# A change to a kernel

A Trainium2 kernel in raw Bass. Each change is traced through the code before it is run; then its result is given, and at the end why.

## The inputs

From the reference program:

~~~python
kernel_name = 'mk_macaron_d2_jaxref_r8_595ff7'
~~~

The reference program's inputs, by name, type and shape:

~~~text
L0_attn_x: float32 [4, 1024, 128]
L0_attn_Wq: float32 [128, 128]
L0_attn_Wk: float32 [128, 128]
L0_attn_Wv: float32 [128, 128]
L0_attn_Wo: float32 [128, 128]
L0_attn_norm_w: float32 [128]
L0_ffn_Wg: float32 [128, 8]
L0_ffn_W1: float32 [8, 128, 256]
L0_ffn_W2: float32 [8, 256, 128]
L1_attn_key_in: float32 [256, 4, 128]
L1_attn_value_in: float32 [256, 4, 128]
L1_attn_ln_g: float32 [128]
L1_attn_ln_b: float32 [128]
L1_attn_Wu: float32 [256, 128]
L1_attn_bu: float32 [256]
L1_attn_Wv: float32 [256, 128]
L1_attn_bv: float32 [256]
L1_attn_Wb: float32 [128, 128]
L1_attn_bb: float32 [128]
L1_attn_qqw: float32 [128]
L1_attn_qqb: float32 [128]
L1_attn_qkw: float32 [128]
L1_attn_qkb: float32 [128]
L1_attn_lqw: float32 [128]
L1_attn_lqb: float32 [128]
L1_attn_lkw: float32 [128]
L1_attn_lkb: float32 [128]
L1_attn_Wo: float32 [128, 256]
L1_attn_bo: float32 [128]
L1_attn_w_rel: float32 [127]
L1_ffn_Wr: float32 [8, 128]
L1_ffn_W1: float32 [8, 128, 512]
L1_ffn_b1: float32 [8, 512]
L1_ffn_W2: float32 [8, 512, 128]
L1_ffn_b2: float32 [8, 128]
~~~

## The kernel

This version passes the check below. Parts that the changes do not touch are left out, as marked.

~~~python
from contextlib import ExitStack
import concourse.bass as bass
from concourse import mybir
F32 = mybir.dt.float32
BF16 = mybir.dt.bfloat16
F16 = mybir.dt.float16
I32 = mybir.dt.int32
ALU = mybir.AluOpType
ACT = mybir.ActivationFunctionType
AX = mybir.AxisListType.X
ds = bass.ds
P = 128
# ... lines 13 to 19 stand in the diff
C_RANK = C_SAMEEXP + 64
C_RESET = 520
C_END = C_RESET + 256
def program(nc, d, out):
    B, L, D = d["x"].shape
    T = B * L
    NT = T // P
    NS = T // NMAX
    TPS = NMAX // P
    F0 = d["w1_0"].shape[2]
    F1 = d["w1_1"].shape[2]
    FC0, FC1 = F0 // P, F1 // P
    CAP = T // E
    EH = d["wuT"].shape[1]
    assert D == P and NT * E == 256 and EH == 2 * P and B == 4
    ctx = ExitStack()
    with ctx:
        def sb(name, shape, dt=F32):
            return ctx.enter_context(nc.sbuf_tensor(name, shape, dt))
        def sem(name):
            return ctx.enter_context(nc.semaphore(name))
        def sems(stage, *names):
            return {n: sem(f"{stage}_{n}") for n in names}
        class Signals(dict):
            def at(self, name, count):
                return self[name], self.base[name] + count
        kinds = {}
        def layer_sems(kind, totals):
            have = kinds.setdefault(kind, {})
            s = Signals()
            s.base = {}
            for n, total in totals.items():
                if n not in have:
                    have[n] = [sem(f"{kind}_{n}"), 0]
                s[n], s.base[n] = have[n]
                have[n][1] += total
            return s
        bank = [ctx.enter_context(nc.psum_tensor(f"bank{i}", [P, NMAX], F32)) for i in range(8)]
        x = sb("x", [P, NT, P])
        xn = sb("xn", [P, NT, P])
        turned = sb("turned", [P, 8192])
        xnT = turned[:, 0:4096]
        xh = turned[:, 4096:6144].bitcast(BF16)
        xl = turned[:, 6144:8192].bitcast(BF16)
        arena = sb("arena", [P, 11520])
# ... lines 65 to 71 stand in the diff
        reset = consts[:, C_RESET:C_RESET + NT * E]
        ones_bf = sb("ones_bf", [P, P], BF16)
        ones_f = sb("ones_f", [P, P])
        eps = sb("eps", [P, 16])
        credit = sb("credit", [P, 32])
        w1h0, w1l0 = (sb(f"w1{h}0", [P, E, F0], BF16) for h in "hl")
        w2h0, w2l0 = (sb(f"w2{h}0", [P, E, FC0, P], BF16) for h in "hl")
        w1h1, w1l1 = (sb(f"w1{h}1", [P, E, F1], BF16) for h in "hl")
        w2h1, w2l1 = (sb(f"w2{h}1", [P, E, FC1, P], BF16) for h in "hl")
        wr0 = sb("wr0", [P, E])
        wr1 = sb("wr1", [P, E])
        BR = 96
        BW = 2 * P + 2 * EH
        brows = sb("brows", [BR, BW], BF16)
        b2rows, borow, uvrows = (brows[:, a:b] for a, b in ((0, P), (P, 2 * P), (2 * P, BW)))
        selector_i = sb("selector", [BR, E * P], mybir.dt.uint16)
        b1T = sb("b1T", [P, E * FC1])
        selector = selector_i[:].bitcast(BF16)
        wqT, wkT, wvT, woT = (sb(n, [P, P]) for n in ("wqT_s", "wkT_s", "wvT_s", "woT_s"))
        wvh, wvl = sb("wvh", [P, P], BF16), sb("wvl", [P, P], BF16)
        normw = sb("normw", [P, 1])
        woTn = woT
        wuv = arena[:, 9344:9344 + 2 * EH]
        wuvh, wuvl = sb("wuvh", [P, 2 * EH], BF16), sb("wuvl", [P, 2 * EH], BF16)
        wbT = sb("wbT_s", [P, P])
        wo1 = sb("wo1", [P, EH // P, P])
        cols = sb("cols", [P, 8])
# ... lines 99 to 121 left out
        ALIGN = {1: P, 2: W}
# ... lines 123 to 147 left out
        ld = sems("load", "consts", "w0", "w2", "w1", "w1b", "consts2", "gla", "gau", "rows")
        pr = sems("prep", "pool", "w0h", "w0l", "w1h", "w1l", "gla", "gau", "gau_mm", "rows")
# ... lines 150 to 154 left out
        def load_sync(sp):
# ... lines 156 to 158 left out
            sp.dma_start(consts[:], d["consts"]).then_inc(ld["consts"], 16)
            sp.dma_start(wr0[:], d["wg"]).then_inc(ld["consts"], 16)
# ... lines 161 to 169 left out
            for t, n in ((wqT, "wqT"), (wkT, "wkT"), (wvT, "wvT"), (woT, "woT"), (normw, "norm_w")):
                sp.dma_start(t[:], d[n]).then_inc(ld["gla"], 16)
            for t, n in ((wuv[:, 0:EH], "wvT1"), (wuv[:, EH:2 * EH], "wuT"), (wbT[:], "wbT"), (cols[:, 0:7], "cols"),
# ... lines 173 to 187 left out
        def split_high(act):
            for st, hi, lo, (q, v) in splits:
                act.wait_ge(ld[q], v)
                for i in range(PIECES):
                    o = slice(SPLIT * i, SPLIT * (i + 1))
                    nc.scalar.activation(hi[:, o], st[:, o], ACT.Copy).then_inc(pr["w1h"], 1)
        def split_low(dve, which):
            st, hi, lo, loads = splits[which]
            for i in range(PIECES):
                o = slice(SPLIT * i, SPLIT * (i + 1))
                dve.wait_ge(pr["w1h"], PIECES * which + i + 1)
                nc.vector.tensor_tensor(lo[:, o], st[:, o], hi[:, o], ALU.subtract).then_inc(pr["w1l"], 1)
        def rows_pool(pool):
# ... lines 201 to 215 left out
            done(nc.gpsimd.tensor_tensor(f, f, a, ALU.subtract))
            done(nc.gpsimd.tensor_copy(b, f))
            done(nc.gpsimd.tensor_tensor(f, f, b, ALU.subtract))
# ... lines 219 to 225 left out
        S_NEG, S_VAL, S_T, S_Y, S_B, S_RS, S_NB = 3, 4, 6, 8, 10, 12, 14
# ... lines 227 to 235 left out
        def moments(dve, q, n, view, twice=False, last=None):
# ... lines 237 to 246 left out
            K = 2 if twice else 1
            done(nc.vector.tensor_tensor(one(0), st(1), st(4), ALU.add), False)
            done(nc.vector.tensor_tensor(one(1), st(1), st(4), ALU.subtract), False)
# ... lines 250 to 266 left out
        def layernorm(src, dst, groups, source_ready=(), halves=False):
            s = layer_sems("ln", dict(stat=NT, chain=len(groups) * MOMENTS[1], scal=len(groups), norm=NT, turned=NS,
# ... lines 269 to 272 left out
            s.update(src=src, dst=dst, groups=[(a, b) for a, b in zip(at, at[1:])], ready=source_ready, halves=halves)
# ... lines 274 to 277 left out
        def moments_by_steps(dve, s, g):
            a, b = s["groups"][g]
            q, n = s.at("chain", g * MOMENTS[1])
# ... lines 281 to 291 left out
            done(nc.vector.tensor_tensor(one(1), st(1), st(4), ALU.subtract))
# ... lines 293 to 326 left out
        def some_steps(chain):
            for _ in range(4):
                next(chain, None)
        def finish_steps(chain):
            for _ in chain:
                pass
        def ln_moments(dve, s, g):
            a, b = s["groups"][g]
            q, base = s.at("chain", g * MOMENTS[1])
# ... lines 336 to 338 left out
        def ln_halves(dve, s, blocks):
            for i in blocks:
                o = slice(NMAX * i, NMAX * (i + 1))
                dve.wait_ge(*s.at("copied", i + 1))
                dve.wait_ge(*s.at("high", i + 1))
                nc.vector.tensor_tensor(xl[:, o], xnT[:, o], xh[:, o], ALU.subtract).then_inc(s["low"], 1)
                yield
        def ln_rows(dve, s, blocks):
            for i in blocks:
                tiles = slice(TPS * i, TPS * (i + 1))
                dve.wait_ge(*s.at("high", i + 1))
                nc.vector.tensor_tensor(xhl[:, tiles, P:2 * P], s["dst"][:, tiles], xhl[:, tiles, 0:P], ALU.subtract)\
                    .then_inc(s["low"], 1)
                yield
        def ln_tensor(pe, s, after):
            for i in range(NS):
                pe.wait_ge(*s.at("norm", TPS * (i + 1)))
                if i >= 2:
                    pe.wait_ge(*s.at("high" if s["halves"] else "copied", i - 1))
                for j in range(TPS):
                    last = nc.tensor.transpose(bank[i % 2][:, P * j:P * (j + 1)], s["dst"][:, TPS * i + j, :], ident)
# ... lines 360 to 363 left out
        def ln_logits(pe, s, router):
            def logits(i):
                pe.wait_ge(*s.at("copied", i + 1))
                for t in range(TPS * i, TPS * (i + 1)):
# ... lines 368 to 371 left out
        def ln_scalar(act, s, after=None):
            def norms(i):
                for g, (a, b) in enumerate(s["groups"]):
                    if a <= TPS * i < b:
                        act.wait_ge(*s.at("scal", g + 1))
                for t in range(TPS * i, TPS * (i + 1)):
                    nc.scalar.activation(s["dst"][:, t, :], s["src"][:, t, :], ACT.Identity,
                                         bias=nwt[:, S_NB, t:t + 1], scale=nwt[:, S_RS, t:t + 1]).then_inc(s["norm"], 1)
            def evict(i):
                o = slice(NMAX * i, NMAX * (i + 1))
# ... lines 382 to 385 left out
                if s["rows"]:
                    tiles = slice(TPS * i, TPS * (i + 1))
                    act.wait_ge(*s.at("norm", TPS * (i + 1)))
# ... lines 389 to 392 left out
            following = [a // TPS for a, b in s["groups"]] if s["halves"] or s["rows"] else []
# ... lines 394 to 411 left out
        def over_e(a):
            return a.unsqueeze(2).to_broadcast([P, NT, E])
        def over_t(a):
            return a.unsqueeze(1).to_broadcast([P, NT, E])
# ... lines 416 to 445 left out
        def moe(stage, ln, index, FC, w1, w2, wr, bias, top2, order, lg=None):
            K, n = (2 if top2 else 1), SLOT_TILES[2 if top2 else 1]
            s = layer_sems("moe", dict(logits=1, exp=1, ptT=2 - K, count=(2 - K) * (SEARCH + 1), thr=2 - K,
                                       prefix=3 - K, placed=3, cols=2 - K, xrow=16 * B,
                                       xhi=(2 - K) * (n // 2), onehot=2 * K,
                                       inv=2 * K, idx=1, half=(K - 1) * NT, turned=n // 2, up=n // 2, gelu=n // 2 * bias, comb=NT,
# ... lines 452 to 455 left out
            s.update(ln=ln, FC=FC, w1=w1, w2=w2, wr=wr, bias=bias, top2=top2, index=index, order=order, K=K, tiles=n)
# ... lines 457 to 596 left out
        def moe_scalar(act, s, meanwhile=None):
            FC = s["FC"]
# ... lines 599 to 608 left out
            def plain(t, k):
                waits(t)
                for i in range(FC // 2):
                    o = slice(NMAX * i, NMAX * (i + 1))
# ... lines 613 to 615 left out
            def biased(t, k, e):
                waits(t)
                for u in range(FC):
                    o = slice(W * u, W * u + W)
# ... lines 620 to 623 left out
                nc.scalar.activation(s["hh"][:, k % 4], s["h32"][:, k % 2], ACT.Copy).then_inc(s["act"], 1)
# ... lines 625 to 643 left out
        def moe_vector(dve, s, early=None, late=None):
            FC, chain, K, tiles = s["FC"], s["route"], s["K"], s["tiles"]
            n = 0
            def done(ins):
                nonlocal n
                n += 1
                ins.then_inc(chain, 1)
                dve.wait_ge(chain, n)
# ... lines 652 to 659 left out
            def shifted():
                done(nc.vector.tensor_tensor(v3(R_B), lg, over_e(small[:, 0, :]), ALU.subtract))
# ... lines 662 to 677 left out
            else:
# ... lines 679 to 682 left out
                done(nc.vector.reciprocal(small[:, 2, :], small[:, 1, :]))
# ... lines 684 to 692 left out
                nc.vector.tensor_copy(pT, bank[7][:, 0:256]).then_inc(s["cols"], 1)
                dve.wait_ge(*s.at("cols", 1))
                mark["counts"] = []
                for i in range(SEARCH):
# ... lines 697 to 699 left out
                    last.then_inc(chain, 1)
                    mark["counts"].append(n + 1)
                    nc.vector.tensor_tensor(i32(grid), i32(cand).unsqueeze(1).to_broadcast([P, 4, 4]),
                                            i32(bits[i % 2]).unsqueeze(2).to_broadcast([P, 4, 4]), ALU.bitwise_or)\
                        .then_inc(chain, 1)
                    nc.vector.tensor_scalar(i32(bits[1 - i % 2]), i32(bits[i % 2]), 2, None, ALU.logical_shift_right).then_inc(chain, 1)
                    n += 3
                    dve.wait_ge(chain, n)
                    dve.wait_ge(*s.at("count", i + 1))
                    done(nc.vector.scalar_tensor_tensor(kept, bank[7][:, 256:260].unsqueeze(1).to_broadcast([P, 4, 4]),
# ... lines 710 to 718 left out
                done(nc.vector.tensor_copy(thr_in[:], goal[0:E].unsqueeze(2).to_broadcast([E, 2, P])))
# ... lines 720 to 726 left out
                done(nc.vector.tensor_tensor(rt[:, R_W, :].rearrange("p (e t) -> p e t", e=E), eqb.rearrange("p (e t) -> p e t", e=E),
                                             bank[7][:, 260 + E:260 + 2 * E].unsqueeze(2).to_broadcast([P, E, NT]), ALU.mult))
# ... lines 729 to 742 left out
            A = ALIGN[K]
            done(nc.vector.tensor_scalar(raw, bank[7][:, TOTAL:TOTAL + E], (A - 1) / 2, 1.0 / A, ALU.add, ALU.mult))
            done(nc.vector.tensor_scalar(before, bank[7][:, WITHIN:WITHIN + E], -1.0, None, ALU.add))
            done(nc.vector.tensor_scalar(whole, raw, ROUND, ROUND, ALU.add, ALU.subtract))
            done(nc.vector.tensor_tensor_scan(upto, ones_f[:, 0:E], whole, 0.0, ALU.mult, ALU.add))
            done(nc.vector.scalar_tensor_tensor(raw, whole, -float(A), before, ALU.mult, ALU.add))
            done(nc.vector.scalar_tensor_tensor(base, upto, float(A), raw, ALU.mult, ALU.add))
            done(nc.vector.tensor_tensor(rt[:, R_C, :].rearrange("p (e t) -> p e t", e=E), inc.rearrange("p (e t) -> p e t", e=E),
                                         base.unsqueeze(2).to_broadcast([P, E, NT]), ALU.add))
            picks = [rt[:, R_K1, :], rt[:, R_D, :]] if K == 2 else [eqb]
            for k, pick in enumerate(picks):
# ... lines 754 to 756 left out
            done(nc.vector.tensor_scalar(end, upto, float(A), None, ALU.mult))
            slot = small[:, 1:1 + K, :]
            done(nc.vector.tensor_scalar(slot_a[:, 0:K], slot, 0.5 - P / 2, 1.0 / P, ALU.add, ALU.mult))
            done(nc.vector.tensor_scalar(slot_hi[:, 0:K], slot_a[:, 0:K], ROUND, ROUND, ALU.add, ALU.subtract))
            done(nc.vector.scalar_tensor_tensor(slot_lo[:, 0:K], slot_hi[:, 0:K], -float(P), slot, ALU.mult, ALU.add))
            dve.wait_ge(ld["consts2"], 64)
            for q in range(2 * K):
                k, part = q // 2, slice(PART * (q % 2), PART * (q % 2) + PART)
# ... lines 765 to 767 left out
                nc.vector.tensor_tensor(lo_hot[q % 2], iota, lo.to_broadcast([P, P, PART]), ALU.is_equal)
                done(nc.vector.tensor_tensor(hi_hot[:, 0:tiles], iota[:, 0:tiles], hi.to_broadcast([P, tiles, PART]),
                                             ALU.is_equal))
                done(nc.vector.tensor_tensor(hi_tok[q % 2][:, 0:tiles], hi_hot[:, 0:tiles],
                                             token_no[:, part].unsqueeze(1).to_broadcast([P, tiles, PART]), ALU.mult))
                nc.vector.memset(srch[:, 23:24], 0.0).then_inc(s["onehot"], 1)
            pairs = s["pairs"]
            done(nc.vector.tensor_tensor(tcmp, starts[:, 2 if K == 1 else 0].unsqueeze(2).to_broadcast([1, UNITS, E]),
                                         end[0:1].unsqueeze(1).to_broadcast([1, UNITS, E]), ALU.is_ge))
# ... lines 777 to 788 left out
            else:
# ... lines 790 to 792 left out
                done(nc.vector.reciprocal(small[:, 5, :], small[:, 0, :]))
# ... lines 794 to 796 left out
            def copy_turned(t, k):
# ... lines 798 to 800 left out
                if K == 1:
# ... lines 802 to 804 left out
                    nc.vector.tensor_tensor(xT[:, W:2 * W], ps, xT[:, 0:W], ALU.subtract).then_inc(s["xT"], 1)
# ... lines 806 to 808 left out
            def low(t, k):
                r = k % 2
                dve.wait_ge(*s.at("act", t + 1 + RING))
                nc.vector.tensor_tensor(s["hl16"][:, k % 4], s["h32"][:, r], s["hh"][:, k % 4], ALU.subtract)\
# ... lines 813 to 842 left out
        def combine(dve, s, quad, next_stats, chain=iter(())):
            K, tiles = s["K"], s["order"][QUAD * quad:QUAD * (quad + 1)]
            gates = [small[:, 3, :], small[:, 4, :]]
            for k in range(K):
                for i, t in enumerate(tiles):
                    at = QUAD * (K * quad + k) + i
                    dve.wait_ge(brought[at % TOK], BROUGHT[s["index"]] + 16 * (at // TOK + 1))
                    if k:
                        dve.wait_ge(*s.at("half", QUAD * quad + i + 1))
                    nc.vector.scalar_tensor_tensor(x[:, t, :], ytok[:, at % TOK], gates[k][:, t:t + 1], x[:, t, :],
                                                   ALU.mult, ALU.add).then_inc(s["comb" if k == K - 1 else "half"], 1)
                    if K == 1:
                        some_steps(chain)
                        dve.wait_ge(*s.at("comb", QUAD * quad + i + 1))
                        next_stats([t])
            if K == 2 and next_stats is not None:
                for i, t in enumerate(tiles):
                    dve.wait_ge(*s.at("comb", QUAD * quad + i + 1))
                    next_stats([t])
        def combine_all(dve, s, next_ln=None):
# ... lines 863 to 868 left out
            blocks = lambda g: halves(dve, next_ln, range(groups[g][0] // TPS, groups[g][1] // TPS))
# ... lines 870 to 874 left out
            def behind():
                for g, (a, b) in enumerate(groups[:-1]):
# ... lines 877 to 881 left out
            chain = behind()
            for quad in range(NT // QUAD):
                combine(dve, s, quad, count, chain)
            finish_steps(chain)
            lows = blocks(len(groups) - 3)
            for step, _ in enumerate(moments_by_steps(dve, next_ln, len(groups) - 1)):
# ... lines 888 to 892 left out
        def rows_sync(sp, s):
            rows = s["xdram"].rearrange("(t p) c -> p t c", p=P)
            for g in range(B):
                tiles = slice(GROUP * g, GROUP * (g + 1))
# ... lines 897 to 917 left out
                for j in range(tiles_of(s["K"], t)):
                    tile = 2 * t + j
                    nc.gpsimd.indirect_dma_start(
                        out=s["xs"][:, 2 * (t % BODY) + j], out_offset=None, in_=s["xdram"],
                        in_offset=bass.IndirectOffsetOnAxis(ap=token[:, tile:tile + 1], axis=0))\
                        .then_inc(gathered[t % BODY], 16)
            if meanwhile is not None:
                meanwhile(pool)
            for r in range(YRING):
                pool.wait_ge(ystored[r], YSTORED[r][s["index"] + 1])
        def moe_bring_all(pool, s):
            for quad in range(NT // QUAD):
                moe_bring(pool, s, quad)
        def moe_bring(pool, s, quad):
            K = s["K"]
            for k in range(K):
                for i, t in enumerate(s["order"][QUAD * quad:QUAD * (quad + 1)]):
                    at = QUAD * (K * quad + k) + i
                    if K == 1 and at >= QUAD and i == 0:
                        pool.wait_ge(brought[(at - 1) % TOK], BROUGHT[s["index"]] + 16 * ((at - 1) // TOK + 1))
                    if at >= TOK:
                        pool.wait_ge(*s.at("comb" if k == K - 1 else "half", QUAD * (quad - TOK // (QUAD * K)) + i + 1))
                    nc.gpsimd.indirect_dma_start(
                        out=ytok[:, at % TOK], out_offset=None, in_=s["ydram"],
                        in_offset=bass.IndirectOffsetOnAxis(ap=slot_i[:, k, t:t + 1], axis=0))\
# ... lines 943 to 949 stand in the diff
        ga["f"] = arena[:, 4096:5120].rearrange("p (k n) -> p k n", k=2)
        ga["a"] = arena[:, 5120:6144].rearrange("p (k n) -> p k n", k=2)
# ... lines 952 to 963 stand in the diff
                pe.wait_ge(*ln.at("copied", i + 1))
                pe.wait_ge(gl["qcopied"], i + 1)
                if i == 0:
                    pe.wait_ge(ld["gla"], LD_GLA)
                nc.tensor.matmul(bank[2 + i % 2][:], wqT[:], xnT[:, NMAX * i:NMAX * (i + 1)], start=True, stop=True)\
                    .then_inc(gl["q"], 1)
            return queries
        def gla_tensor(pe, ln):
            pe.wait_ge(*ln.at("high", NS))
            pe.wait_ge(*ln.at("low", NS))
            pe.wait_ge(pr["gla"], 4)
            A, KV, O, DS, Y, FB = (bank[0], bank[1]), (bank[2], bank[3]), bank[4], bank[5], bank[6], bank[7]
            pe.wait_ge(gl["qcopied"], NS + 2)
            def keys(half):
                pe.wait_ge(gl["fused"], half + 1)
                nc.tensor.matmul(FB[:], wkT[:], xnT[:, ds(NMAX * half, NMAX)], start=True, stop=True).then_inc(gl["f"], 1)
            def batch(b, last):
                def stage1(i):
                    n, k, c = CH * b + i, i // TPS, slice(P * (i % TPS), P * (i % TPS) + P)
                    tok = ds(2 * NMAX * b + P * i, P)
                    kv = KV[i % 2]
                    pe.wait_ge(gl["act1"], n + 1)
# ... lines 986 to 992 stand in the diff
                        .then_inc(gl["st1"], 1)
                def stage2(i):
# ... lines 995 to 1009 stand in the diff
                    pe.wait_ge(gl["ycopied"], n + 1)
                    nc.tensor.matmul(Y[:, 0:P], ga["oT"][:, i % 2], woTn[:], start=True, stop=True)
                    nc.tensor.matmul(Y[:, P + i:P + i + 1], ga["sq"][:, i % 2], ones_f[:, 0:1], start=True, stop=True)\
                        .then_inc(gl["y"], 1)
                for i in range(CH + 2):
                    if i < CH:
                        stage1(i)
                    if 1 <= i <= CH:
# ... lines 1018 to 1024 stand in the diff
            with pe.Fori(0, B - 1) as b:
                batch(b, False)
            batch(B - 1, True)
        def gla_queries_scalar(act):
            def queries(i):
                act.wait_ge(gl["q"], i + 1)
                nc.scalar.activation(ga["qT"][:, NMAX * i:NMAX * (i + 1)], bank[2 + i % 2][:], ACT.Silu)\
                    .then_inc(gl["qcopied"], 1)
            return queries
        def gla_scalar(act, ln):
# ... lines 1035 to 1045 stand in the diff
                    act.wait_ge(gl["st2"], n + 1)
                    nc.scalar.activation(ga["ktv"][:, i % 2], bank[2 + i % 2][:, 0:2 * P].rearrange("p (a f) -> p a f", a=2),
                                         ACT.Copy).then_inc(gl["act1"], 1)
                def copy2(i):
                    n = CH * b + i
                    act.wait_ge(gl["st2"], n + 3)
                    act.wait_ge(gl["y"], n + 1)
                    nc.scalar.activation(ga["oT"][:, i % 2], bank[4][:, 0:P], ACT.Copy)
                    nc.scalar.activation(ga["sq"][:, i % 2], bank[4][:, 0:P], ACT.Square).then_inc(gl["act2"], 1)
                def copy3(i):
                    n = CH * b + i
                    act.wait_ge(gl["y"], n + 3)
                    copy = nc.scalar.activation(gy[:, ds(n, 1), :], bank[6][:, 0:P].unsqueeze(1), ACT.Copy)
                    if i == CH - 1:
# ... lines 1060 to 1072 stand in the diff
            with act.Fori(0, B - 1) as b:
                batch(b, False)
# ... lines 1075 to 1099 stand in the diff
            for ap in (ga["zero"], ga["am"]):
                last = nc.vector.memset(ap, 0.0)
            last.then_inc(pr["gla"], 1)
            dve.wait_ge(ld["gla"], LD_GLA)
            nc.vector.tensor_copy(wvh[:], wvT[:]).then_inc(pr["gla"], 1)
# ... lines 1105 to 1157 stand in the diff
            ms, rs = nwt[:, S_VAL, :], nwt[:, S_RS, :]
            n = 0
            def done(ins):
                nonlocal n
                n += 1
                ins.then_inc(gl["rs"], 1)
                dve.wait_ge(gl["rs"], n)
            dve.wait_ge(gl["ycopied"], NT + 1)
            done(nc.vector.tensor_scalar(ms, ga["ss"][:], 1.0 / P, 1e-6, ALU.mult, ALU.add))
            newton(done, ms, *(nwt[:, i, :] for i in (S_T, S_Y, S_B)), rs)
            chain = iter(())
            for g, (a, b) in enumerate(next_ln["groups"]):
                for t in range(a, b):
                    nc.vector.scalar_tensor_tensor(x[:, t, :], gy[:, t, :], rs[:, t:t + 1], x[:, t, :], ALU.mult, ALU.add)\
                        .then_inc(gl["add"], 1)
                    next(chain, None)
                for t in range(a, b):
                    dve.wait_ge(gl["add"], t + 1)
                    ln_stats(next_ln, [t])
                    next(chain, None)
                finish_steps(chain)
                chain = moments_by_steps(dve, next_ln, g)
            finish_steps(chain)
        NJ = L // P
        au = sems("gau", "stat", "chain", "scal", "norm", "moved", "turned", "copied", "high", "low", "b", "bs", "uvp", "uv",
                  "qkp", "qkc", "dve", "z", "zt", "ztc", "o", "add", "rb", "sel", "rows")
        l6 = sems("logits6", "stat", "scal", "norm", "turned", "copied", "lg", "lgc", "hl", "xrow0", "xrow1")
# ... lines 1185 to 1196 left out
        def gau_pool(pool):
            pool.wait_ge(ld["gau"], LD_GAU)
            for n in range(B):
                for i in range(2):
                    nc.gpsimd.tensor_scalar(rotqk[:, n, P * i:P * i + P], rot[:, n, :], cols[:, 3 + i:4 + i], 0.0,
# ... lines 1202 to 1205 left out
            nc.gpsimd.tensor_tensor(wuvl[:], wuv, wuvh[:], ALU.subtract).then_inc(pr["gau"], 1)
        def gau_select(pool):
            nc.gpsimd.memset(rot_sel, 0.0).then_inc(au["sel"], 1)
            pool.wait_ge(au["sel"], 1)
            for i in range(2):
                nc.gpsimd.tensor_copy(rot_sel[:, i].rearrange("p (q f) -> p q f", q=3)[:, :, 0],
                                      cols[:, 5 + i:6 + i].to_broadcast([P, 3])).then_inc(au["sel"], 1)
        def gau_rows(pool):
# ... lines 1214 to 1224 left out
            done(nc.gpsimd.tensor_tensor(rot_f, rot_f, rot_hi, ALU.subtract))
            done(nc.gpsimd.tensor_copy(rot_hi, rot_f))
            done(nc.gpsimd.tensor_copy(rot_rows[32:64], rot_hi[32:64]))
            done(nc.gpsimd.tensor_tensor(rot_f, rot_f, rot_hi, ALU.subtract))
# ... lines 1229 to 1237 left out
        def gau_scalar_bias(act):
            act.wait_ge(au["rb"], 1)
            for i in range(2):
                nc.scalar.activation(rot_f[:, NMAX * i:NMAX * (i + 1)], bank[2 + i][0:BR, :], ACT.Copy).then_inc(au["rb"], 1)
        def rows6_pool(pool, j):
# ... lines 1243 to 1248 left out
            nc.gpsimd.tensor_tensor(x6hl[:, j % 2, :, P:2 * P], x6, x6hl[:, j % 2, :, 0:P], ALU.subtract)\
# ... lines 1250 to 1262 left out
        def gau_tensor(pe, router):
# ... lines 1264 to 1270 left out
            def values(j):
                pe.wait_ge(au["low"], j + 1)
                for n in range(B):
                    at = B * j + n
                    ps = bank[1 + n % 2][:]
                    tok = slice(P * j + L * n, P * j + L * n + P)
# ... lines 1277 to 1279 left out
                    nc.tensor.matmul(ps, xh[:, tok], wuvh[:], start=False, stop=False)
                    nc.tensor.matmul(ps, xl[:, tok], wuvh[:], start=False, stop=False)
                    nc.tensor.matmul(ps, xh[:, tok], wuvl[:], start=False, stop=True).then_inc(au["uvp"], 1)
# ... lines 1283 to 1308 left out
            def turn6(j):
# ... lines 1310 to 1316 left out
                for n, t in enumerate(step_tiles(j)):
                    last = nc.tensor.transpose(bank[0][:, P * n:P * n + P], xn[:, t, :], ident)
                last.then_inc(l6["turned"], 1)
            def outputs(j):
# ... lines 1321 to 1323 left out
                nc.tensor.matmul(bank[7][:].rearrange("p (n f) -> p n f", n=B), ones_bf[0:BR, 0:P],
                                 borow.unsqueeze(1).to_broadcast([BR, B, P]), start=True, stop=False)
# ... lines 1326 to 1350 left out
        def gau_scalar(act):
            warm(act, ACT.Silu)
            def base(j):
                act.wait_ge(au["b"], j + 1)
                nc.scalar.activation(bs[:, j % 2], bank[0][:], ACT.Silu, bias=cols[:, 2:3]).then_inc(au["bs"], 1)
            def norms(j):
# ... lines 1357 to 1359 left out
                for n, t in enumerate(step_tiles(j)):
                    nc.scalar.activation(x2n[:, j % 2, n], x[:, t, :], ACT.Identity, bias=nwt[:, S_NB + 1, t:t + 1],
                                         scale=nwt[:, S_RS + 1, t:t + 1]).then_inc(au["norm"], 1)
                act.wait_ge(au["norm"], B * (j + 1))
                for n, t in enumerate(step_tiles(j)):
                    nc.scalar.activation(x[:, t, :], x[:, t, :], ACT.Identity, bias=nwt[:, S_NB, t:t + 1],
                                         scale=nwt[:, 0, t:t + 1]).then_inc(au["moved"], 1)
# ... lines 1367 to 1372 left out
            def turned(j):
                act.wait_ge(au["turned"], j + 1)
                ps = bank[0][:].rearrange("p (n f) -> p n f", n=B)
                for t, q in ((xnT, "copied"), (xh, "high")):
                    nc.scalar.activation(by_step(t)[:, j], ps, ACT.Identity, bias=cols[:, 1:2], scale=cols[:, 0:1])\
                        .then_inc(au[q], 1)
            def heads(j):
                for h in range(2):
                    act.wait_ge(au["qkp"], 2 * j + h + 1)
                    nc.scalar.activation(qk[:, j % 2, 2 * h:2 * h + 2], bank[3 + h][:].rearrange("p (a f) -> p a f", a=2),
                                         ACT.Copy).then_inc(au["qkc"], 1)
            def norms6(j):
                act.wait_ge(l6["scal"], j + 1)
                for t in step_tiles(j):
                    nc.scalar.activation(xn[:, t, :], x[:, t, :], ACT.Identity, bias=nwt[:, S_NB, t:t + 1],
                                         scale=nwt[:, S_RS, t:t + 1]).then_inc(l6["norm"], 1)
            def turned_z(j):
# ... lines 1390 to 1392 left out
                for h in range(2):
                    last = nc.scalar.activation(zT[:, 2 * h:2 * h + 2],
                                                bank[5 + h][:].rearrange("p (a c f) -> p a c f", a=2, c=2), ACT.Copy)
# ... lines 1396 to 1399 left out
            def logits(j):
                act.wait_ge(l6["lg"], j + 1)
                nc.scalar.activation(lg_row.rearrange("p (n j e) -> p j n e", n=B, e=E)[:, j],
                                     bank[0][:, 0:B * E].rearrange("p (n e) -> p n e", n=B), ACT.Copy).then_inc(l6["lgc"], 1)
# ... lines 1404 to 1417 left out
        def gau_vector(dve, s):
# ... lines 1419 to 1435 left out
            def low(j):
                dve.wait_ge(au["copied"], j + 1)
                dve.wait_ge(au["high"], j + 1)
                nc.vector.tensor_tensor(by_step(xl)[:, j], by_step(xnT)[:, j], by_step(xh)[:, j], ALU.subtract)\
                    .then_inc(au["low"], 1)
            def scales_and_heads(five, six, j):
# ... lines 1442 to 1448 left out
                def moved(ins):
                    nonlocal chained
                    chained += 1
                    ins.then_inc(au["chain"], 1)
                def moments_so_far():
                    dve.wait_ge(au["chain"], chained)
# ... lines 1455 to 1460 left out
                def product(n):
                    return nc.vector.tensor_tensor(junk[:, OFF[n]:OFF[n] + n + 1],
                                                   qk[:, par, n, 0:P].unsqueeze(1).to_broadcast([P, n + 1, P]),
# ... lines 1464 to 1473 left out
                def half():
# ... lines 1475 to 1483 left out
                if moving:
                    moved(nc.vector.tensor_tensor(one(0), st(1), st(4), ALU.add))
                    moved(nc.vector.tensor_tensor(one(1), st(1), st(4), ALU.subtract))
# ... lines 1487 to 1523 left out
                if moving:
                    half()
# ... lines 1526 to 1542 left out
                if moving:
                    half()
# ... lines 1545 to 1558 left out
                if moving:
                    half()
# ... lines 1561 to 1627 left out
        def _(pool):
# ... lines 1629 to 1631 left out
            pool.wait_ge(ld["consts"], 32)
# ... lines 1633 to 1638 left out
            nc.gpsimd.tensor_tensor(w1l0[:], st_w1_0, w1h0[:], ALU.subtract).then_inc(pr["w0l"], 1)
            nc.gpsimd.tensor_tensor(w2l0[:], st_w2_0, w2h0[:], ALU.subtract).then_inc(pr["w0l"], 1)
# ... lines 1641 to 1680 left out
            gau_scalar_bias(act)
            moe_scalar(act, moe3)
            act.wait_ge(ld["gau"], LD_GAU)
            gau_scalar(act)
            moe_scalar(act, moe6)
        @block.tensor
        def _(pe):
            pe.wait_ge(ld["consts"], 32)
            moe_tensor(pe, moe0, [(pr["w0l"], 2)])
            ln_tensor(pe, ln1, gla_queries(pe, ln1))
            gla_tensor(pe, ln1)
            moe_tensor(pe, moe2)
            pe.wait_ge(pr["w1l"], 2 * PIECES)
            pe.wait_ge(ld["w1"], LD_W1)
            pe.wait_ge(pr["rows"], ROWS_DONE)
            moe_tensor(pe, moe3, [(au["rb"], 3)], biases=True)
            gau_tensor(pe, wr1[:])
            moe_tensor(pe, moe6)
def kernel(**inputs):
    import numpy as np
    import concourse.bacc as bacc
    from concourse.bass_utils import run_bass_kernel_spmd as run
    a = {k: np.asarray(v) for k, v in inputs.items()}
    c = np.ascontiguousarray
    f = np.float32
# ... lines 1706 to 1712 stand in the diff
    consts[:, C_SAMEEXP:C_SAMEEXP + P // 2] = bits(k[:, None] % E == k[None, :] % E).view(f)
    consts[:, C_RANK:C_RANK + E] = (E - np.arange(E)).astype(f)[None]
    consts[:, C_RESET:C_RESET + 256] = (np.arange(256) % 32 != 0).astype(f)[None]
    half = P // 2
    inv = (f(10000.0) ** (-np.arange(half, dtype=f) / f(half))).astype(f)
    rot = np.zeros((P, 4, P), f)
    i = np.arange(half)
    for n in range(4):
        ang = (f(n) * inv).astype(f)
        s, co = np.sin(ang).astype(f), np.cos(ang).astype(f)
        rot[i, n, i] = co
        rot[i + half, n, i] = -s
        rot[i + half, n, i + half] = co
        rot[i, n, i + half] = s
    T = a['L0_attn_x'].shape[0] * a['L0_attn_x'].shape[1]
    NT = T // P
    PART = NT // 2
    tokens = P * np.arange(NT)[None] + k[:, None] - T // 2
    iotas = np.concatenate([np.broadcast_to(np.repeat(k, PART), (P, P * PART)), tokens], 1)
    iotas = np.ascontiguousarray(iotas.astype(np.float16)).view(np.uint16)
    uv = np.concatenate([a['L1_attn_bv'], a['L1_attn_bu']])
    tail = np.concatenate([a['L1_attn_bo'], uv])
    brows = np.concatenate([a['L1_ffn_b2'], np.zeros((E, tail.shape[0]), f)], 1)
    brows[0, -tail.shape[0]:] = tail
    b1T = a['L1_ffn_b1'].reshape(E, -1, P).transpose(2, 0, 1).reshape(P, -1)
# ... lines 1738 to 1742 left out
    arrays = {
        "x": a['L0_attn_x'], "consts": consts, "wg": a['L0_ffn_Wg'], "w1_0": a['L0_ffn_W1'], "w2_0": a['L0_ffn_W2'],
# ... lines 1745 to 1748 left out
        "iotas": iotas, "starts": np.stack([2 * P * np.arange(NT + E), 8 ** (np.arange(NT + E) % 8), P * np.arange(NT + E)]).astype(f)[None],
        "wvT1": a['L1_attn_Wv'].T, "wuT": a['L1_attn_Wu'].T, "wbT": a['L1_attn_Wb'].T,
        "cols": np.stack([a['L1_attn_' + n] for n in ('ln_g', 'ln_b', 'bb', 'qqw', 'qkw', 'qqb', 'qkb')], 1),
# ... lines 1752 to 1764 left out
~~~

## The check

Each version is built for the chip and then run in the instruction-level simulator with its race detector on. The run must end, and the outputs must be finite and agree with the reference within bounds. A version can fail by a data race, a semaphore race, a deadlock, NaN or inf, wrong values, a read of memory that it has not written, or a refusal by the build. The simulator fills memory that was never written with NaN and refuses most reads of bytes that still belong to an earlier tile.

## Change 1, to the kernel above

~~~diff
--- before.py
+++ after.py
@@ -13,7 +13,7 @@
 E = 8
 NMAX = 512
 C_IDENT = 0
-C_NEGMASK = 128
+C_CAUSAL = 128
 C_STRICT = 256
 C_BACK = C_STRICT + 64
 C_SAMEEXP = C_BACK + 64
@@ -65,7 +65,7 @@
         consts = sb("consts", [P, C_END])
         ident = consts[:, C_IDENT:C_IDENT + P]
         ident_bf = sb("ident_bf", [P, P], BF16)
-        negmask = consts[:, C_NEGMASK:C_NEGMASK + P]
+        causal = consts[:, C_CAUSAL:C_CAUSAL + P]
         strict, back = (consts[:, i:i + P // 2].bitcast(BF16) for i in (C_STRICT, C_BACK))
         same_expert = consts[:, C_SAMEEXP:C_SAMEEXP + P // 2].bitcast(BF16)
         rank_w = consts[:, C_RANK:C_RANK + E]
@@ -943,7 +943,7 @@
                         .then_inc(brought[at % TOK], 16)
         CH = NT // B
         HALF = P // 2
-        gl = sems("gla", "q", "qcopied", "f", "fused", "a", "products", "inverses", "chain", "update", "dve", "scaled",
+        gl = sems("gla", "q", "qcopied", "f", "fused", "a", "products", "inverses", "ends", "chain", "update", "pre", "scaled",
                   "kv", "st1", "act1", "am", "st2", "state", "act2", "y", "ycopied", "rs", "add")
         ga = {}
         ga["qT"] = arena[:, 0:4096]
@@ -952,12 +952,15 @@
         ga["c"] = arena[:, 6144:7168].rearrange("p (k n) -> p k n", k=2)
         ga["r"] = arena[:, 7168:8192].rearrange("p (k n) -> p k n", k=2)
         ga["k"] = arena[:, 8192:9216].rearrange("p (k n) -> p k n", k=2)
-        for i, n in enumerate(("kt", "v", "am", "oT", "sq", "S", "tmp")):
+        for i, n in enumerate(("kt", "v", "am", "oT", "sq", "S", "pre")):
             o = 9216 + 256 * i
             ga[n] = arena[:, o:o + 256].rearrange("p (k n) -> p k n", k=2)
         ga["ktv"] = arena[:, 9216:9728].rearrange("p (a k n) -> p k a n", a=2, k=2)
         ga["zero"] = arena[:, 11008:11136]
         ga["ss"] = sb("gla_ss", [P, NT])
+        ga["ends"] = sb("gla_ends", [P, CH])
+        UPD = CH - 1
+        PAIR = 2 * P
         gy = xn
         def gla_queries(pe, ln):
             def queries(i):
@@ -986,7 +989,7 @@
                     nc.tensor.matmul(kv[:, P:2 * P], xh[:, tok], wvh[:], start=True, stop=False)
                     nc.tensor.matmul(kv[:, P:2 * P], xl[:, tok], wvh[:], start=False, stop=False)
                     nc.tensor.matmul(kv[:, P:2 * P], xh[:, tok], wvl[:], start=False, stop=True)
-                    pe.wait_ge(gl["scaled"], 2 * b + k + 3)
+                    pe.wait_ge(gl["scaled"], CH // 2 * b + i // 2 + 5)
                     nc.tensor.transpose(kv[:, 0:P], ga["k"][:, k, c], ident).then_inc(gl["kv"], 1)
                     pe.wait_ge(gl["am"], n + 1)
                     nc.tensor.matmul(A[i % 2][:, 0:P], ga["k"][:, k, c], ga["qT"][:, tok], start=True, stop=True)\
@@ -995,15 +998,17 @@
                     n = CH * b + i
                     tok = ds(2 * NMAX * b + P * i, P)
                     pe.wait_ge(gl["act1"], n + 3)
-                    pe.wait_ge(gl["dve"], n + 1)
-                    nc.tensor.matmul(DS[:, 0:P], ga["kt"][:, i % 2], ga["v"][:, i % 2], start=True, stop=True)\
-                        .then_inc(gl["update"], 1)
                     pe.wait_ge(gl["am"], n + 3)
                     pe.wait_ge(gl["act2"], n + 1)
-                    nc.tensor.matmul(O[:, 0:P], ga["v"][:, i % 2], ga["am"][:, i % 2], start=True, stop=False)
-                    state = ga["S"][:, i % 2] if i > 0 else ga["zero"]
-                    pe.wait_ge(gl["state"], n + 1)
-                    nc.tensor.matmul(O[:, 0:P], state, ga["qT"][:, tok], start=False, stop=True).then_inc(gl["st2"], 1)
+                    last = nc.tensor.matmul(O[:, 0:P], ga["v"][:, i % 2], ga["am"][:, i % 2], start=True, stop=i == 0)
+                    if i > 0:
+                        pe.wait_ge(gl["state"], UPD * b + i)
+                    if i < UPD:
+                        update = nc.tensor.matmul(DS[:, 0:P], ga["kt"][:, i % 2], ga["v"][:, i % 2], start=True, stop=True)
+                        update.then_inc(gl["update"], 1)
+                    if i > 0:
+                        last = nc.tensor.matmul(O[:, 0:P], ga["S"][:, i % 2], ga["qT"][:, tok], start=False, stop=True)
+                    last.then_inc(gl["st2"], 1)
                 def stage3(i):
                     n = CH * b + i
                     pe.wait_ge(gl["act2"], n + 2)
@@ -1018,7 +1023,7 @@
                         stage2(i - 1)
                     if i >= 2:
                         stage3(i - 2)
-                    if i in (2, 6) and not last:
+                    if i in (1, 5) and not last:
                         keys(2 * b + 2 + i // 4)
             keys(0)
             keys(1)
@@ -1035,11 +1040,16 @@
             warm(act, ACT.Sigmoid)
             def decay(half, k):
                 act.wait_ge(gl["f"], half + 1)
-                act.wait_ge(gl["scaled"], half + 1)
+                act.wait_ge(gl["scaled"], 2 * half + 2)
                 nc.scalar.activation(ga["f"][:, k], bank[7][:], ACT.Sigmoid).then_inc(gl["fused"], 1)
                 act.wait_ge(gl["fused"], half + 2)
                 nc.scalar.activation(ga["a"][:, k], ga["f"][:, k], ACT.Sigmoid).then_inc(gl["a"], 1)
             def batch(b, last):
+                def pre(i):
+                    act.wait_ge(gl["ends"], 2 * b + 1 + i // (TPS - 1))
+                    act.wait_ge(gl["state"], UPD * b + i)
+                    nc.scalar.activation(ga["pre"][:, i % 2], ga["S"][:, i % 2], ACT.Copy, scale=ga["ends"][:, i:i + 1])\
+                        .then_inc(gl["pre"], 1)
                 def copy1(i):
                     n = CH * b + i
                     act.wait_ge(gl["kv"], n + 1)
@@ -1060,13 +1070,15 @@
                         copy = nc.scalar.activation(ga["ss"][:, ds(CH * b, CH)], bank[6][:, P:P + CH], ACT.Copy)
                     copy.then_inc(gl["ycopied"], 1)
                 for i in range(CH + 2):
+                    if 1 <= i - 1 < UPD:
+                        pre(i - 1)
                     if i < CH:
                         copy1(i)
                     if 1 <= i <= CH:
                         copy2(i - 1)
                     if i >= 2:
                         copy3(i - 2)
-                    if i in (2, 6) and not last:
+                    if i in (1, 5) and not last:
                         decay(2 * b + 2 + i // 4, i // 4)
             decay(0, 0)
             decay(1, 1)
@@ -1075,25 +1087,36 @@
             batch(B - 1, True)
         def gla_pool(pool):
             c, r, f, kn = (ga[n] for n in ("c", "r", "f", "k"))
+            cols = ga["c"].rearrange("p k n -> p (k n)")
+            second_ends = cols.rearrange("p (j f) -> p j f", f=P)[:, :, P - 1]
+            first_ends = cols.rearrange("p (j f) -> p j f", f=P)[:, :, HALF - 1]
             for b in range(B):
                 for k in range(2):
                     half = 2 * b + k
                     q = ga["qT"][:, NMAX * half:NMAX * (half + 1)]
+                    pool.wait_ge(gl["fused"], half + 2)
+                    if half >= 2:
+                        pool.wait_ge(gl["st1"], TPS * (half - 1))
+                    nc.gpsimd.tensor_scalar(kn[:, k], f[:, k], -1.0, 1.0, ALU.mult, ALU.add).then_inc(gl["chain"], 1)
                     pool.wait_ge(gl["products"], half + 1)
+                    o = slice(0, TPS - 1) if k == 0 else slice(TPS - 1, CH - 1)
+                    nc.gpsimd.tensor_tensor(ga["ends"][:, o], second_ends[:, o], first_ends[:, o.start + 1:o.stop + 1], ALU.mult)\
+                        .then_inc(gl["ends"], 1)
                     nc.gpsimd.tensor_tensor(q, q, c[:, k], ALU.mult).then_inc(gl["chain"], 1)
-                    nc.gpsimd.tensor_scalar(kn[:, k], f[:, k], 1.0, 1.0, ALU.subtract, ALU.mult).then_inc(gl["chain"], 1)
-                    pool.wait_ge(gl["inverses"], half + 1)
-                    pool.wait_ge(gl["chain"], 3 * half + 2)
-                    nc.gpsimd.tensor_tensor(kn[:, k], kn[:, k], r[:, k], ALU.mult).then_inc(gl["chain"], 1)
-                    pool.wait_ge(gl["chain"], 3 * half + 3)
-                    first = lambda v: v.rearrange("p (j h f) -> p j h f", h=2, f=HALF)[:, :, 0]
-                    middle = lambda v: first(v)[:, :, HALF - 1:HALF].to_broadcast([P, TPS, HALF])
-                    q1, k1 = first(q), first(kn[:, k])
-                    nc.gpsimd.tensor_tensor(q1, q1, middle(r[:, k]), ALU.mult)
-                    nc.gpsimd.tensor_tensor(k1, k1, middle(c[:, k]), ALU.mult).then_inc(gl["scaled"], 1)
+                    for piece in range(2):
+                        o = slice(PAIR * piece, PAIR * (piece + 1))
+                        first = lambda v: v.rearrange("p (j h f) -> p j h f", h=2, f=HALF)[:, :, 0]
+                        middle = lambda v: first(v)[:, :, HALF - 1:HALF].to_broadcast([P, 2, HALF])
+                        q1, k1 = first(q[:, o]), first(kn[:, k, o])
+                        pool.wait_ge(gl["inverses"], 2 * half + piece + 1)
+                        pool.wait_ge(gl["chain"], 4 * half + 2 + piece)
+                        nc.gpsimd.tensor_tensor(kn[:, k, o], kn[:, k, o], r[:, k, o], ALU.mult).then_inc(gl["chain"], 1)
+                        nc.gpsimd.tensor_tensor(q1, q1, middle(r[:, k, o]), ALU.mult)
+                        pool.wait_ge(gl["chain"], 4 * half + 3 + piece)
+                        nc.gpsimd.tensor_tensor(k1, k1, middle(c[:, k, o]), ALU.mult).then_inc(gl["scaled"], 1)
         def gla_credits(dve):
-            for i, (q, v) in enumerate((("qcopied", 2), ("fused", 1), ("scaled", 2), ("act1", 2), ("am", 2), ("state", 1),
-                                        ("act2", 1), ("st2", 2), ("y", 2), ("ycopied", 1), ("dve", 1))):
+            for i, (q, v) in enumerate((("qcopied", 2), ("fused", 1), ("scaled", 4), ("act1", 2), ("am", 2),
+                                        ("act2", 1), ("st2", 2), ("y", 2), ("ycopied", 1))):
                 nc.vector.memset(credit[:, i:i + 1], 0.0).then_inc(gl[q], v)
         def gla_vector(dve, next_ln):
             c, r, a = (ga[n] for n in ("c", "r", "a"))
@@ -1105,53 +1128,56 @@
             dve.wait_ge(pr["gla"], 2)
             nc.vector.tensor_tensor(wvl[:], wvT[:], wvh[:], ALU.subtract).then_inc(pr["gla"], 1)
             nc.vector.tensor_scalar(woTn[:], woT[:], normw[:, 0:1], None, ALU.mult).then_inc(pr["gla"], 1)
-            def products(half, k, states):
+            def products(half, k):
                 dve.wait_ge(gl["a"], half + 1)
-                dve.wait_ge(gl["state"], states)
                 for h in range(NMAX // HALF):
                     seg = slice(HALF * h, HALF * h + HALF)
                     last = nc.vector.tensor_tensor_scan(c[:, k, seg], a[:, k, seg], ga["zero"][:, 0:HALF], 1.0,
                                                         ALU.mult, ALU.add)
                 last.then_inc(gl["products"], 1)
-            def inverses(half, k):
+            def inverses(half, k, piece):
+                o = slice(PAIR * piece, PAIR * (piece + 1))
                 dve.wait_ge(gl["products"], half + 1)
-                nc.vector.reciprocal(r[:, k], c[:, k]).then_inc(gl["inverses"], 1)
+                nc.vector.reciprocal(r[:, k, o], c[:, k, o]).then_inc(gl["inverses"], 1)
             def batch(b, last):
                 def mask(i):
                     n = CH * b + i
                     A, am = bank[i % 2], ga["am"][:, i % 2]
                     dve.wait_ge(gl["st1"], n + 1)
                     dve.wait_ge(gl["st2"], n + 1)
-                    nc.vector.tensor_tensor(am[0:HALF], A[0:HALF, 0:P], negmask[0:HALF], ALU.mult)
-                    nc.vector.tensor_tensor(am[HALF:P, HALF:P], A[HALF:P, HALF:P], negmask[HALF:P, HALF:P],
+                    nc.vector.tensor_tensor(am[0:HALF], A[0:HALF, 0:P], causal[0:HALF], ALU.mult)
+                    nc.vector.tensor_tensor(am[HALF:P, HALF:P], A[HALF:P, HALF:P], causal[HALF:P, HALF:P],
                                             ALU.mult).then_inc(gl["am"], 1)
                 def state(i):
                     n = CH * b + i
-                    e2 = c[:, i // TPS, P * (i % TPS) + P - 1:P * (i % TPS) + P]
-                    nx = min(i + 1, CH - 1)
-                    e1 = c[:, nx // TPS, P * (nx % TPS) + HALF - 1:P * (nx % TPS) + HALF]
-                    cur = ga["S"][:, i % 2] if i > 0 else ga["zero"]
-                    dve.wait_ge(gl["update"], n + 1)
-                    dve.wait_ge(gl["state"], n + 1)
-                    nc.vector.tensor_tensor(ga["tmp"][:, i % 2], cur, bank[5][:, 0:P], ALU.subtract).then_inc(gl["dve"], 1)
-                    dve.wait_ge(gl["dve"], n + 2)
+                    dve.wait_ge(gl["update"], UPD * b + i + 1)
+                    if i in (0, TPS - 1):
+                        dve.wait_ge(gl["ends"], 2 * b + 1 + i // (TPS - 1))
+                    if i > 0:
+                        dve.wait_ge(gl["pre"], (UPD - 1) * b + i)
                     dve.wait_ge(gl["st2"], n + 2)
-                    nc.vector.tensor_scalar(ga["S"][:, (i + 1) % 2], ga["tmp"][:, i % 2], e2, e1, ALU.mult, ALU.mult)\
+                    nc.vector.scalar_tensor_tensor(ga["S"][:, (i + 1) % 2], bank[5][:, 0:P], ga["ends"][:, i:i + 1],
+                                                   ga["pre"][:, i % 2] if i > 0 else ga["zero"], ALU.mult, ALU.add)\
                         .then_inc(gl["state"], 1)
-                for i in range(CH + 1):
-                    if i < CH:
-                        mask(i)
-                    if i >= 1:
+                for i in range(CH):
+                    mask(i)
+                    if 1 <= i <= UPD:
                         state(i - 1)
-                    if i == CH or (last and i >= 4):
+                    if i in (0, 1):
+                        inverses(2 * b + 1, 1, i)
+                    if last:
                         continue
-                    half, k = 2 * b + 1 + i // 4, (1 + i // 4) % 2
-                    if i % 4 == 0:
-                        products(half, k, CH * b + i + 1)
-                    elif i % 4 == 1:
-                        inverses(half, k)
-            products(0, 0, 1)
-            inverses(0, 0)
+                    if i in (TPS, TPS + 1):
+                        inverses(2 * b + 2, 0, i - TPS)
+                    if i == TPS - 1:
+                        dve.wait_ge(gl["ends"], 2 * b + 2)
+                        products(2 * b + 2, 0)
+                    if i == CH - 1:
+                        products(2 * b + 3, 1)
+            products(0, 0)
+            inverses(0, 0, 0)
+            inverses(0, 0, 1)
+            products(1, 1)
             with dve.Fori(0, B - 1) as b:
                 batch(b, False)
             batch(B - 1, True)
@@ -1706,7 +1732,7 @@
     k = np.arange(P)
     consts = np.zeros((P, C_END), f)
     consts[:, C_IDENT:C_IDENT + P] = np.eye(P, dtype=f)
-    consts[:, C_NEGMASK:C_NEGMASK + P] = -(k[:, None] <= k[None, :]).astype(f)
+    consts[:, C_CAUSAL:C_CAUSAL + P] = (k[:, None] <= k[None, :]).astype(f)
     bits = lambda m, v=0x3f80: np.where(m, v, 0).astype(np.uint16)
     consts[:, C_STRICT:C_STRICT + P // 2] = bits(k[:, None] < k[None, :]).view(f)
     consts[:, C_BACK:C_BACK + P // 2] = bits(k[:, None] >= k[None, :], 0xbf80).view(f)
~~~

### Trace

1. Hunks in diff order:
 - `C_NEGMASK`/`negmask` become `C_CAUSAL`/`causal`, and the host constant turns from -1 to +1.
 - Semaphore list: `dve` leaves; `ends` and `pre` enter.
 - `ga["tmp"]` becomes `ga["pre"]`; new `ga["ends"]` [P, CH]; `UPD = CH - 1`, `PAIR = 256`.
 - PE `stage1`: new `scaled` target. `stage2`: the DS matmul (bank 5) moves after the first O matmul (bank 4), chunk 7 loses it, and chunk 0 loses the state matmul.
 - `keys`/`decay` move from i in (2, 6) to (1, 5); `decay` gets a new `scaled` target.
 - ACT gains `pre(i)`.
 - Pool: k built as 1-f earlier, `ends` products, scaling in two pieces. Credits: `scaled` 4, `state` and `dve` gone.
 - DVE: `products`, `inverses`, `state` and the batch loop are rescheduled.

2. Constants. `NT * E == 256` with E = 8 gives NT = 32. B = 4, so CH = 8, UPD = 7, TPS = 512/128 = 4. There are 8 halves, two per batch.

3. Signs. Old k was f-1 with a negated mask and `cur - update`. New k is `f * -1 + 1` with a positive mask and S' = update*ends + S*ends. `ends[j]` is c at column 128j+127 times c at 128(j+1)+63, the old e2*e1. The algebra agrees.

4. `scaled`. Credit 4, two increments per half. Chunk i of batch b needs piece 4b + i//2, so the count is 4 + 4b + i//2 + 1, exactly `CH // 2 * b + i // 2 + 5`. `decay(half)` waits `2 * half + 2`: half 2 waits 6, meaning both pieces of half 0, so f[:,0] and a[:,0] are free. This closes.

5. Pool `chain`. Four increments per half: k, q, and one per piece. Before piece 0 the wait is 4*half+2 (k and q done); after k*r it is 4*half+3. Piece 1 uses 3 and 4. All match. k[:,k] is rewritten after `st1` reaches `TPS * (half - 1)`: half 2 waits 4, chunks 0..3; half 3 waits 8. This closes.

6. Does `st2` for chunk 0 release kt/v too early? For i = 0, `last` is the O matmul issued before the update matmul, and `last.then_inc(gl["st2"], 1)` fires on it. `copy1(2)` overwrites `ktv[:, 0]` after `st2` >= n+1, which does not cover the update. It also waits `kv` >= n+1, raised by the transpose in `stage1(2)`, which PE issues after `stage2(0)`. The Trainium skill's TensorE page states that MATMULs start and complete in program order, so the update is finished by then. This closes.

7. Bank 5 and `state`. There are 7 increments per batch and no credit. `stage2(i)` waits `UPD * b + i`, so state(i-1) has read bank 5 before update i. For i = 0 of the next batch, `stage2(7)` already waited 7b+7. State(i) rewrites S[(i+1)%2] after `st2` >= n+2, so chunk i-1's read is done, and after `pre` >= 6b+i, which covers pre(i-1)'s read of that slot. `pre` runs for i = 1..6, six per batch, matching `(UPD - 1) * b + i`. `pre[i%2]` is rewritten only after state(i-1), hence after state(i-2) read it. These close. The new state operation has one PSUM tensor and one SBUF tensor, which is legal.

8. Overwriting c and r. `products(2b+2, 0)` at i = 3 follows mask(3), whose `st1` implies `scaled` for chunk 3, hence half 2b is finished on Pool; `dve.wait_ge(gl["ends"], 2 * b + 2)` protects c column 511, read for ends[3]. `products(2b+3, 1)` follows mask(7), so half 2b+1 is finished. Pool rewrites ends[0:3] only after `products(2b+2)`, which DVE issues after state(2), itself after pre(2). ends[3:7] follows state(6) likewise. This closes.

9. `ends` counts. Pool is the only incrementer:
 `nc.gpsimd.tensor_tensor(ga["ends"][:, o], ...).then_inc(gl["ends"], 1)`, once per half. The credit list has no `ends`. The total over the kernel is 8. After half 2b the count is 2b+1; after half 2b+1 it is 2b+2.
 DVE's state waits `2 * b + 1 + i // (TPS - 1)` only for i = 0 (2b+1) and i = 3 (2b+2). Correct.
 ACT's `pre(i)` waits `2 * b + 1 + i // (TPS - 1)` for every i from 1 to 6: i = 1, 2 give 2b+1; i = 3, 4, 5 give 2b+2; i = 6 gives 6 // 3 = 2, hence 2b+3. ends[6] is complete at 2b+2, so this asks for one half too many.

10. Is pre(6) really issued? The ACT loop is `for i in range(CH + 2)` with `if 1 <= i - 1 < UPD: pre(i - 1)`. At i = 7, i-1 = 6 < 7, so yes, in every batch including `batch(B - 1, True)`.

11. Batches 0..2. pre(6) waits `ends` >= 2b+3, raised in half 2b+2. Pool needs `fused` >= 2b+4 (decay(2b+2), ACT i = 1), `st1` >= 8b+4, and `products` >= 2b+3 (DVE i = 3). Those precede ACT's i = 7 and do not depend on pre(6). The early batches pass, only later than necessary.
 The loops before that also make progress: decay(2b+2) at ACT i = 1 needs keys at PE i = 1, after stage2(0), which needs copy1(0) and mask(0). decay(2b+3) at i = 5 needs half 2b+1's pieces, fed by inverses at DVE i = 0 and 1.

12. Batch 3. pre(6) waits 2*3 + 1 + 2 = 9. Pool's loops end at half 7 with `ends` = 8. No further increment exists: the name is new in this diff, the whole of `gla_pool` is printed, and `gla_tensor` is called once. ACT therefore blocks at i = 7. DVE's state(6) waits `pre` >= 6*3+6 = 24 while only 23 arrive; PE's stage2(7) waits `state` >= 28. DVE, PE and everything after stall. This is independent of schedule.

13. Weighing. The rest of the counts and the reuse of S, `pre`, c, r, k, f and banks 5 and 7 close, and the values agree algebraically. The single fault is certain: `act.wait_ge(gl["ends"], 2 * b + 1 + i // (TPS - 1))` at i = 6 in the last batch demands 9 of a semaphore that ends at 8. No race or wrong read was found to come before it. The forecast is a hang on the Scalar engine.

Verdict before the run: it deadlocks (chance of passing: 3 in 100).

### Result

The version deadlocked.

~~~text
DeadlockException: Deadlock detected!
simulate(): machine quiescent with 5 timeline(s) still parked — deadlock:
  The program has branches, so an instruction said to be still to come may never run.
  Core 0: ACT is stuck at I-6808 (EventSemaphore, just before kernel.py:1051): gla_ends (Sem158) is 8 and must be >= 9. Everything found on this core that adds to it has run; PL I-804 (TensorTensor, kernel.py:1103) is the last in program order.
  Core 0: DVE is stuck at I-3431 (EventSemaphore, just before kernel.py:1159): gla_pre (Sem161) is 23 and must be >= 24. ACT I-6809 (Activation, kernel.py:1051) would add 1, but comes 1 instruction after I-6808, where ACT is stuck.
  Core 0: PE is stuck at I-10575 (EventSemaphore, just before kernel.py:1003): gla_act1 (Sem165) is 33 and must be >= 34. ACT I-6812 (Activation, kernel.py:1057) would add 1, but comes 3 instructions after I-6808, where ACT is stuck.
  Core 0: PL is stuck at I-841 (EventSemaphore, just before kernel.py:920): moe_xrow (Sem224) is 64 and must be >= 128. SP I-144 (DMACopy, kernel.py:899) would add 16, but SP is stuck at it; 7 more instructions would add to it.
  Core 0: SP is stuck at I-144 (DMACopy, kernel.py:899): ln_norm (Sem211) is 64 and must be >= 72. ACT I-6829 (Activation, kernel.py:378) would add 1, but comes 14 instructions after I-6808, where ACT is stuck; 63 more instructions would add to it.
~~~

## Trying a fix

Steps 9 to 12 found this fault: ACT's `gla_ends` is 8 and must be >= 9, the wait of `pre(6)` in batch 3; DVE's `gla_pre`, 23 against 24, follows. The repair must cap the half offset at 1, since `ends[3:7]` arrive together at `2 * b + 2`.

~~~diff
--- before.py
+++ after.py
@@ -1047,5 +1047,5 @@
             def batch(b, last):
                 def pre(i):
-                    act.wait_ge(gl["ends"], 2 * b + 1 + i // (TPS - 1))
+                    act.wait_ge(gl["ends"], 2 * b + 1 + min(i // (TPS - 1), 1))
                     act.wait_ge(gl["state"], UPD * b + i)
                     nc.scalar.activation(ga["pre"][:, i % 2], ga["S"][:, i % 2], ACT.Copy, scale=ga["ends"][:, i:i + 1])\
~~~

`pre(6)` now waits for `2 * b + 2`, so batch 3 asks for 8, which Pool reaches. The earlier batches let `pre(6)` start sooner, but `ends[3:7]` is rewritten only behind `products(2 * b + 3, 1)`, issued after `state(6)`, which waits for `pre(6)`. The remaining risk is a second fault behind the hang: a race near the end of the stage, or values that were never compared. The closed counts make a pass likely. Chance of passing: 88 in 100.

The patched version passed the check.

The run confirms that the capped wait lets every engine finish with values inside the bounds and no race reported; the patched version was not run on a chip. The patch cures the fault and gives up no overlap and no part of the change. DVE's wait with the same quotient needs no mending, since it is issued only for i = 0 and i = 3.

## Why change 1 failed

The rule comes from the code: a wait must not ask for more than all increments of its semaphore supply. Before the change there was no `ends` count to overrun: `state(i)` took `e2` and `e1` straight from `c`, which DVE itself had written. A chip would hang too (not run): no instruction adds the ninth increment, and the Trainium skill's page on debugging hangs lists unsatisfiable semaphore waits as a cause.

The trace in hindsight. Step 9 decided it, with steps 10 and 12, and all three hold. Step 12 names PE's `state` wait; the message shows PE parked at `act1` 34, the earlier wait of the same `stage2(7)` (n + 3 with n = 31). The result settles that batches 0 to 2 get through, as step 11 held. The patched version differs from the failing one only in this wait, so the closures in steps 4 to 8 met no objection in the simulator. The waits and increments behind the deciding steps are all printed; the call of `gla_pool` stands in left-out lines, and the message, with `gla_ends` at 8 and everything that adds to it run, bears out the total in step 9.

To carry over. When a wait target indexes groups by integer division, evaluate it at the largest index actually issued in the last batch and compare it with the total of all increments; an excess can hide in earlier batches that borrow the next batch's increment.
